# Weight ternarisation rewritten to int16 rounding, bit-pattern transposes on TensorE and clamping at the PSUM copy, with the work moved from GpSimd to ScalarE and VectorE

A Trainium2 kernel in raw Bass, reviewed for correctness before it was run.

## The reference

~~~python
import numpy as np
import jax
import jax.numpy as jnp
def _softmax(x, axis=-1):
    return jax.nn.softmax(x, axis=axis)
def _gelu(x):
    return jax.nn.gelu(x, approximate=True)
def _silu(x):
    return jax.nn.silu(x)
def _sigmoid(x):
    return jax.nn.sigmoid(x)
def _layernorm(x, axis=-1, eps=1e-05):
    m = jnp.mean(x, axis=axis, keepdims=True)
    v = jnp.var(x, axis=axis, keepdims=True)
    return (x - m) / jnp.sqrt(v + eps)
def _scatter_add(tgt, idx, src, axis=0):
    return tgt.at[idx].add(src)
def _segment_sum(src, seg, n):
    return jax.ops.segment_sum(src, seg, n)
kernel_name = 'mk_adaln_ffn_d1_seqx_r8_feb0cd'
def setup_inputs(seed: int=0):
    np.random.seed(seed)
    _w = jnp.asarray
    def _rec_inputs():
        import jax
        import jax.numpy as jnp
        _rk = jax.random.key(seed)
        x = -0.0003929 + 0.9999 * jax.random.normal(jax.random.fold_in(_rk, 1), (64, 32, 512), jnp.float32)
        _lenS = 32 - jax.random.randint(jax.random.fold_in(_rk, 7), (64,), 0, max(1, 32 // 4) + 1, jnp.int32)
        _lenS2 = 32 - jax.random.randint(jax.random.fold_in(_rk, 8), (64,), 0, max(1, 32 // 4) + 1, jnp.int32)
        itok_B_8_3872 = jax.random.randint(jax.random.fold_in(_rk, 11), (64,), 8, 3873, jnp.int32)
        return (x, itok_B_8_3872)
    x, itok_B_8_3872 = _rec_inputs()
    def _L0_cond_setup():
        import math
        import jax, jax.numpy as jnp
        import numpy as np
        H, N, B, L = (32, 64, 16, 512)
        DT_MIN, DT_MAX = (0.001, 0.1)
        def _get_kernel(log_dt, C, log_A_real, A_imag, length):
            Cc = C[..., 0] + 1j * C[..., 1]
            dt = jnp.exp(log_dt)
            A = -jnp.exp(log_A_real) + 1j * A_imag
            dtA = A * dt[:, None]
            P = dtA[:, :, None] * jnp.arange(length, dtype=jnp.float32)
            Cs = Cc * (jnp.exp(dtA) - 1.0) / A
            K = 2.0 * jnp.einsum('hn,hnl->hl', Cs, jnp.exp(P)).real
            return K
        key = jax.random.key(seed)
        ks = jax.random.split(key, 6)
        u = jax.random.normal(ks[0], (B, H, L), dtype=jnp.float32)
        length = jax.random.randint(ks[1], (B,), 0, L)
        log_dt = jax.random.uniform(ks[2], (H,), dtype=jnp.float32) * (math.log(DT_MAX) - math.log(DT_MIN)) + math.log(DT_MIN)
        C = jax.random.normal(ks[3], (H, N, 2), dtype=jnp.float32)
        log_A_real = jnp.log(0.5 * jnp.ones((H, N), dtype=jnp.float32))
        A_imag = math.pi * jnp.broadcast_to(jnp.arange(N, dtype=jnp.float32), (H, N))
        D = jax.random.normal(ks[4], (H,), dtype=jnp.float32)
        return {'u': u, 'length': length, 'log_dt': log_dt, 'C': C, 'log_A_real': log_A_real, 'A_imag': A_imag, 'D': D}
    _L0_cond_all = _L0_cond_setup()
    _L0_cond_in = {k: v for k, v in _L0_cond_all.items() if k in ('log_dt', 'C', 'log_A_real', 'A_imag', 'D')}
    del _L0_cond_all
    def _L0_ffn_setup():
        import jax, jax.numpy as jnp
        import numpy as np
        import math
        SQRT7 = math.sqrt(7.0)
        EPS = 1e-05
        def int4_quant(x):
            beta = jnp.mean(jnp.abs(x), axis=-1, keepdims=True)
            x_q = jnp.clip(jnp.round(x * SQRT7 / (beta + EPS)), -8, 7)
            return x_q * (beta * SQRT7) / SQRT7
        def int8_quant(x):
            gamma = jnp.max(jnp.abs(x), axis=-1, keepdims=True)
            x_q = jnp.clip(jnp.round(x * 127.0 / (gamma + EPS)), -128, 127)
            return x_q * gamma / 127.0
        def bitlinear(x, w, scale):
            w_mean = jnp.mean(jnp.abs(w))
            w_q = jnp.clip(jnp.round(w / (w_mean + EPS)), -1.0, 1.0)
            w_eff = w_q * w_mean * scale
            return jnp.einsum('...i,oi->...o', x, w_eff)
        key = jax.random.key(seed)
        ks = jax.random.split(key, 4)
        H, I = (512, 1376)
        B, S = (2, 256)
        x = jax.random.normal(ks[0], (B, S, H), dtype=jnp.float32)
        w_gate = jax.random.uniform(ks[1], (I, H), jnp.float32, -1.0, 1.0) / np.sqrt(H)
        w_up = jax.random.uniform(ks[2], (I, H), jnp.float32, -1.0, 1.0) / np.sqrt(H)
        w_down = jax.random.uniform(ks[3], (H, I), jnp.float32, -1.0, 1.0) / np.sqrt(I)
        ones = jnp.ones((1,), jnp.float32)
        return {'x': x, 'w_gate': w_gate, 'w_up': w_up, 'w_down': w_down, 's_gate': ones, 's_up': ones, 's_down': ones}
    _L0_ffn_all = _L0_ffn_setup()
    _L0_ffn_in = {k: v for k, v in _L0_ffn_all.items() if k in ('w_gate', 'w_up', 'w_down', 's_gate', 's_up', 's_down')}
    del _L0_ffn_all
    return {'x': x, 'itok_B_8_3872': itok_B_8_3872, 'L0_cond_log_dt': _L0_cond_in['log_dt'], 'L0_cond_C': _L0_cond_in['C'], 'L0_cond_log_A_real': _L0_cond_in['log_A_real'], 'L0_cond_A_imag': _L0_cond_in['A_imag'], 'L0_cond_D': _L0_cond_in['D'], 'L0_ffn_w_gate': _L0_ffn_in['w_gate'], 'L0_ffn_w_up': _L0_ffn_in['w_up'], 'L0_ffn_w_down': _L0_ffn_in['w_down'], 'L0_ffn_s_gate': _L0_ffn_in['s_gate'], 'L0_ffn_s_up': _L0_ffn_in['s_up'], 'L0_ffn_s_down': _L0_ffn_in['s_down']}
def reference(x, itok_B_8_3872, L0_cond_log_dt, L0_cond_C, L0_cond_log_A_real, L0_cond_A_imag, L0_cond_D, L0_ffn_w_gate, L0_ffn_w_up, L0_ffn_w_down, L0_ffn_s_gate, L0_ffn_s_up, L0_ffn_s_down):
    import jax
    import jax.numpy as jnp
    def _L0_cond_ref(u, length, log_dt, C, log_A_real, A_imag, D):
        import math
        import jax, jax.numpy as jnp
        import numpy as np
        H, N, B, L = (32, 64, 16, 512)
        DT_MIN, DT_MAX = (0.001, 0.1)
        def _get_kernel(log_dt, C, log_A_real, A_imag, length):
            Cc = C[..., 0] + 1j * C[..., 1]
            dt = jnp.exp(log_dt)
            A = -jnp.exp(log_A_real) + 1j * A_imag
            dtA = A * dt[:, None]
            P = dtA[:, :, None] * jnp.arange(length, dtype=jnp.float32)
            Cs = Cc * (jnp.exp(dtA) - 1.0) / A
            K = 2.0 * jnp.einsum('hn,hnl->hl', Cs, jnp.exp(P)).real
            return K
        Bq, Hq, Lq = u.shape
        mask = (jnp.arange(Lq) < length[:, None]).astype(u.dtype)
        u_m = u * mask[:, None, :]
        kernel = _get_kernel(log_dt, C, log_A_real, A_imag, Lq)
        n = 2 * Lq
        k_f = jnp.fft.rfft(kernel, n=n)
        u_f = jnp.fft.rfft(u_m, n=n)
        y = jnp.fft.irfft(u_f * k_f, n=n)[..., :Lq]
        y = y + u_m * D[:, None]
        return y * mask[:, None, :]
    def _L0_ffn_ref(x, w_gate, w_up, w_down, s_gate, s_up, s_down):
        import jax, jax.numpy as jnp
        import numpy as np
        import math
        SQRT7 = math.sqrt(7.0)
        EPS = 1e-05
        def int4_quant(x):
            beta = jnp.mean(jnp.abs(x), axis=-1, keepdims=True)
            x_q = jnp.clip(jnp.round(x * SQRT7 / (beta + EPS)), -8, 7)
            return x_q * (beta * SQRT7) / SQRT7
        def int8_quant(x):
            gamma = jnp.max(jnp.abs(x), axis=-1, keepdims=True)
            x_q = jnp.clip(jnp.round(x * 127.0 / (gamma + EPS)), -128, 127)
            return x_q * gamma / 127.0
        def bitlinear(x, w, scale):
            w_mean = jnp.mean(jnp.abs(w))
            w_q = jnp.clip(jnp.round(w / (w_mean + EPS)), -1.0, 1.0)
            w_eff = w_q * w_mean * scale
            return jnp.einsum('...i,oi->...o', x, w_eff)
        xq = int4_quant(x)
        gate = bitlinear(xq, w_gate, s_gate)
        up = bitlinear(xq, w_up, s_up)
        gate = jnp.square(jax.nn.relu(gate))
        inter = int8_quant(up * gate)
        return bitlinear(inter, w_down, s_down)
    x = x + _L0_ffn_ref(_L0_cond_ref(x, itok_B_8_3872, L0_cond_log_dt, L0_cond_C, L0_cond_log_A_real, L0_cond_A_imag, L0_cond_D), L0_ffn_w_gate, L0_ffn_w_up, L0_ffn_w_down, L0_ffn_s_gate, L0_ffn_s_up, L0_ffn_s_down)
    return x
_drawn_inputs = setup_inputs
def setup_inputs(seed=0):
    import zlib
    import numpy as np
    out = dict(_drawn_inputs(seed))
    spreads = {'L0_cond_log_A_real': (-0.6931471824645996, 0.2)}
    factors = {}
    for name, (base, spread) in spreads.items():
        noise = np.random.default_rng([zlib.crc32(name.encode()), seed]).standard_normal(out[name].shape)
        drawn = base * np.exp(spread * noise) if base else spread * noise
        out[name] = jnp.asarray(drawn.astype(out[name].dtype))
    for name, factor in factors.items():
        out[name] = (out[name] * factor).astype(out[name].dtype)
    return out
~~~

## The kernel before

This version passed the check below.

Parts that the change does not touch are left out, as marked.

~~~python
from contextlib import ExitStack
import concourse.bass as bass
from concourse import mybir
P = 128
ALU = mybir.AluOpType
ACT = mybir.ActivationFunctionType
AX = mybir.AxisListType
BF16 = mybir.dt.bfloat16
F32 = mybir.dt.float32
I32 = mybir.dt.int32
ROUND = 1.5 * 2.0 ** 23
EPS = 1e-5
SQRT7 = 7.0 ** 0.5
LOG2E = 1.4426950408889634
LN2_HI, LN2_LO = 0.693145751953125, 1.42860677e-06
TWO_PI = (6.28125, 0.0019352436065673828, 6.3618434e-08)
HALF_PI = 1.5707963267948966
def adaln_ffn(nc, x, length, log_dt, C, log_A_real, A_imag, Dskip,
              w_gate, w_up, w_down, s_gate, s_up, s_down, out):
    B, H, L = x.shape
    N = log_A_real.shape[1]
    I = w_gate.shape[0]
    assert B * 2 == P and L == 4 * P and N * 2 == P and w_gate.shape[1] == L
    T = B * H // P
    KB = L // P
    IB = -(-I // P)
    IR = I - (IB - 1) * P
    HG = H // 2
    JB = 32
    JA = L // JB
    CH = [(0, 416), (416, 512), (928, I - 928)]
    NC = len(CH)
    IG = -(-IB // 2)
    SPLIT = 6
    IT_SPLIT = 6
    k_back = nc.dram_tensor("k_back", [H, L + P], F32, kind="Internal")
    with ExitStack() as ctx:
        def sb(name, shape, dt=F32):
            return ctx.enter_context(nc.sbuf_tensor(name, shape, dt))
        def psum(name):
            return ctx.enter_context(nc.psum_tensor(name, [P, 512], F32))
        def sem(name):
            return ctx.enter_context(nc.semaphore(name))
# ... lines 44 to 49 left out
        wt_ps = [up_ps[0], up_ps[1], gate_ps[0], gate_ps[1]]
        DOWN_ACT, DOWN_DVE = (0, 2, 4, 5), (1, 3)
        def down_bank(g):
            return conv_ps if g in DOWN_DVE else down_ps
        ident = sb("ident", [P, P])
        ident_bf = sb("ident_bf", [P, P], BF16)
        averaging = sb("averaging", [P, P])
        zeros = sb("zeros", [HG, P])
        round_col = sb("round_col", [P, 1])
        unround_col = sb("unround_col", [P, 1])
        steps = sb("steps", [P, L])
        par_in = sb("par_in", [HG, 5, 2, N])
        c_in = sb("c_in", [HG, 2, N, 2])
        ldt_in = sb("ldt_in", [HG, 2])
        par = sb("par", [P, 5, HG])
        ex = sb("ex", [P, 2, HG])
        ek = sb("ek", [P, 2 * HG])
        er = sb("er", [P, 2 * HG])
        eq = sb("eq", [P, 2 * HG])
# ... lines 69 to 82 left out
        c2 = sb("c2", [P, 2, HG])
        f = sb("f", [P, 2, 2 * HG, JB + 1])
        ka = sb("ka", [P, 2, HG, JA])
        kb1 = sb("kb1", [P, HG, JB])
        d_sel = sb("d_sel", [P, JA])
        d_row = sb("d_row", [P, HG, JB])
        d_in = sb("d_in", [P, HG])
        k_sb = sb("k_sb", [3 * 32, HG, JB])
        raw = [sb("raw_gate", [P, IB, L]), sb("raw_up", [P, IB, L]), sb("raw_down", [P, KB, I])]
        tern = [sb("tern_gate", [P, IB, L], BF16), sb("tern_up", [P, IB, L], BF16),
                sb("tern_down", [P, KB, I], BF16)]
        gate_t = sb("gate_t", [P, KB, I], BF16)
        up_t = sb("up_t", [P, KB, I], BF16)
        down_t = sb("down_t", [P, IB, L], BF16)
        wsum = sb("wsum", [P, 3, 2])
        weps = sb("weps", [P, 3])
        winv = sb("winv", [P, 3])
        scl = sb("scl", [P, 3])
        wscale = sb("wscale", [P, 3])
        wscale_dn = sb("wscale_dn", [P, 1])
# ... lines 103 to 148 left out
        ident_ready = sem("ident_ready")
        par_turned = sem("par_turned")
        par_copied = sem("par_copied")
        tables_ready = sem("tables_ready")
        k_summed = sem("k_summed")
        k_ready = sem("k_ready")
        w_summed = sem("w_summed")
        w_mean_ps = sem("w_mean_ps")
        winv_ready = sem("winv_ready")
        w_rounded = sem("w_rounded")
        w_tern = [[sem(f"w_tern{m}{i}") for i in range(2)] for m in range(3)]
        w_turned = sem("w_turned")
        w_copied = sem("w_copied")
        down_turned = sem("down_turned")
        down_act_copied = sem("down_act_copied")
        down_dve_copied = sem("down_dve_copied")
        xt_turned = sem("xt_turned")
        xt_copied = sem("xt_copied")
        conv_done = sem("conv_done")
        y_masked = sem("y_masked")
        y_summed = sem("y_summed")
        yscale_ready = sem("yscale_ready")
# ... lines 171 to 184 left out
        out_ready = sem("out_ready")
        def wait(eng, s, v):
            if not isinstance(v, int) or v > 0:
                eng.wait_ge(s, v)
        def weight_part(m, i):
            first, n = (SPLIT * P, I) if m == 2 else (SPLIT, IB)
            cut = slice(0, first) if i == 0 else slice(first, n)
# ... lines 192 to 196 left out
        LOOP0, LOOP1 = 2, T - 2
        def iterations(eng, body, last=T):
            for m in range(LOOP0):
                body(m, m // 2, m % 2, m)
            with eng.Fori(LOOP0 // 2, LOOP1 // 2) as i:
                for p in range(2):
                    body(2 * i + p, i, p, None)
            for m in range(LOOP1, last + 1):
                body(m, m // 2, m % 2, m)
        def down_blocks(g):
            c, bank = 2 * g, down_bank(g)[:].bitcast(BF16)
            if c < IB - 1:
                return down_t[:, c:c + 2, :], bank.rearrange("p (c o) -> p c o", c=2)
            return down_t[0:IR, c, :], bank[0:IR, 0:L]
        PAR_LOADS, REST_LOADS = 5, 5
        K_EARLY = 4
        K_PARTS = [(0, 0, K_EARLY), (0, K_EARLY, HG), (1, 0, HG)]
        block = ctx.enter_context(nc.Block())
        @block.sync
        def _(sp):
# ... lines 217 to 220 left out
            ):
                sp.dma_start(dst, src).then_inc(par_loaded, 16)
            def load_x(tile, p):
                for half in range(2):
                    sp.dma_start(x_in[p][half_rows(half), :], in_dram(x, tile, half)).then_inc(x_loaded[p], 16)
            def load_inner(m, w):
                full = w[0:(IB - 1) * P, :].rearrange("(c p) k -> p c k", p=P)
                sp.dma_start(raw[m][:, 0:SPLIT, :], full[:, 0:SPLIT, :]).then_inc(w_loaded[m][0], 16)
                sp.dma_start(raw[m][:, SPLIT:IB - 1, :], full[:, SPLIT:, :]).then_inc(w_loaded[m][1], 16)
                sp.dma_start(raw[m][0:IR, IB - 1, :], w[(IB - 1) * P:I, :]).then_inc(w_loaded[m][1], 16)
            load_inner(0, w_gate)
            load_inner(1, w_up)
# ... lines 233 to 235 left out
            for i in range(2):
                s = weight_part(2, i)
                sp.dma_start(raw[2][s], down_rows[s]).then_inc(w_loaded[2][i], 16)
            sp.wait_ge(zeros_ready, 1)
            for g in range(2):
                heads = k_back.ap()[g * HG:(g + 1) * HG]
                sp.dma_start(heads[:, L:L + P], zeros[:]).then_inc(k_zeroed, 16)
            def load_toep(tile, p):
                src = bass.AP(k_back, (2 * tile) * (L + P), [[1, P], [L + P, 2], [1, L]])
                sp.dma_start(toep[p][:], src).then_inc(toep_loaded[p], 16)
            def store_k(i):
                g, h0, h1 = K_PARTS[i]
                sp.wait_ge(k_ready, i + 1)
                dst = k_back.ap()[g * HG + h0:g * HG + h1, 0:L].rearrange("h (a b) -> a h b", b=JB)
                sp.dma_start(dst, k_sb[32 * i:32 * i + JA, h0:h1, :]).then_inc(k_stored[i], 16)
            store_k(0)
            sp.wait_ge(k_zeroed, 32)
# ... lines 253 to 277 left out
        def _(pool):
            nc.gpsimd.memset(ident[:], 0.0).then_inc(pool_consts, 1)
            nc.gpsimd.iota(steps_i, pattern=[[1, L]], base=0, channel_multiplier=0).then_inc(pool_consts, 1)
            pool.wait_ge(pool_consts, 1)
            nc.gpsimd.affine_select(out=ident[:], in_=ident[:], compare_op=ALU.not_equal, fill=1.0, base=0,
                                    pattern=[[-1, P]], channel_multiplier=1).then_inc(pool_consts, 1)
            for dst, src in (
                (len_i[0:B], length.rearrange("(b a) -> b a", a=1)),
                (len_i[B:P], length.rearrange("(b a) -> b a", a=1)),
                (scl[:, 0:1], bass.AP(s_gate.tensor, 0, [[0, P], [1, 1]])),
                (scl[:, 1:2], bass.AP(s_up.tensor, 0, [[0, P], [1, 1]])),
                (scl[:, 2:3], bass.AP(s_down.tensor, 0, [[0, P], [1, 1]])),
            ):
                pool.dma_start(dst, src).then_inc(rest_loaded, 16)
            def weight_round(m, i):
                pool.wait_ge(winv_ready, m + 1)
                s = weight_part(m, i)
                nc.gpsimd.tensor_scalar(raw[m][s], raw[m][s], winv[:, m:m + 1], ROUND,
                                        ALU.mult, ALU.add).then_inc(w_rounded, 1)
            steps_done = [0]
            def step(ins):
                ins.then_inc(pool_step, 1)
                steps_done[0] += 1
                pool.wait_ge(pool_step, steps_done[0])
            def both(a):
                return a.broadcast_to([P, 2, HG])
            tt = nc.gpsimd.tensor_tensor
            pool.wait_ge(cs_inputs, 1)
            w = f[:, :, 0:HG, 1]
            tt(c1[:], w, both(par[:, 2:3]), ALU.mult)
            step(tt(c2[:], w, both(par[:, 3:4]), ALU.mult))
            tt(cs[:, 0], c1[:, 0], c2[:, 1], ALU.subtract)
            step(tt(cs[:, 1], c1[:, 1], c2[:, 0], ALU.add))
            tt(c1[:], cs[:], both(avec[:, 0:1]), ALU.mult)
            step(tt(c2[:], cs[:], both(avec[:, 1:2]), ALU.mult))
            tt(cs[:, 0], c1[:, 0], c2[:, 1], ALU.add)
            step(tt(cs[:, 1], c1[:, 1], c2[:, 0], ALU.subtract))
            tt(cs[:], cs[:], both(inv_a2[:, 2:3]), ALU.mult).then_inc(cs_ready, 1)
            for m in range(2):
                for i in range(2):
                    weight_round(m, i)
            weight_round(2, 0)
            pool.wait_ge(w_rounded, 5)
            s = weight_part(2, 0)
            nc.gpsimd.tensor_scalar(tern[2][s], raw[2][s], 1.0, -ROUND, ALU.mult, ALU.add).then_inc(w_tern[2][0], 1)
        @block.tensor
        def _(pe):
            pe.wait_ge(pool_consts, 3)
            pe.wait_ge(par_packed, 1)
            for i in range(5):
                mm = pe.transpose(tr_act_ps[:, i * HG:(i + 1) * HG],
                                  par_in[:, i].rearrange("h g n -> h (g n)"), ident[0:HG, 0:HG])
            mm.then_inc(par_turned, 1)
            def mean(m):
                pe.wait_ge(w_summed, 2 * (m + 1))
                wait(pe, winv_ready, m)
                for i in range(2):
                    mm = pe.matmul(down_ps[:, m:m + 1], averaging[:], wsum[:, m, i:i + 1],
                                   start=(i == 0), stop=(i == 1))
                mm.then_inc(w_mean_ps, 1)
            def xt(n, j, p):
                pe.wait_ge(x_loaded[p], 32 * (j + 1))
                wait(pe, xt_copied, n)
                wait(pe, it_act_copied, n - 2)
                for i in range(KB):
                    mm = pe.transpose(tr_act_ps[:, i * P:(i + 1) * P], x_in[p][:, i * P:(i + 1) * P], ident[:])
                mm.then_inc(xt_turned, 1)
            def conv(n, j, p):
                pe.wait_ge(xt_copied, n + 1)
                pe.wait_ge(toep_loaded[p], 16 * (j + 1))
                wait(pe, y_masked, n)
                for i in range(KB):
                    for half in range(2):
                        mm = pe.matmul(conv_ps[half * B:(half + 1) * B, 0:L - i * P],
                                       x_t[:, i, half * B:(half + 1) * B], toep[p][:, half, i * P:L],
                                       start=(i == 0), stop=(i == KB - 1))
                mm.then_inc(conv_done, 1)
            def qt(n):
                pe.wait_ge(y_quant, n + 1)
                wait(pe, q_copied, n)
                wait(pe, it_dve_copied, n - 1)
                for i in range(KB):
                    mm = pe.transpose(tr_dve_ps[:, i * P // 2:(i + 1) * P // 2].bitcast(BF16),
                                      y_q[:, i * P:(i + 1) * P], ident_bf[:])
                mm.then_inc(q_turned, 1)
            def turn_inner(m, g0, groups):
                for g in groups:
                    k = g0 + g
                    pe.wait_ge(w_tern[m][0 if 2 * g + 2 <= SPLIT else 1], 1)
                    wait(pe, w_copied, k - 3)
                    bank = wt_ps[k % 4][:].bitcast(BF16).rearrange("p (k c) -> p k c", k=KB)
                    for c in range(2 * g, min(2 * g + 2, IB)):
                        r = P if c < IB - 1 else IR
                        o = (c - 2 * g) * P
                        for i in range(KB):
                            mm = pe.transpose(bank[:, i, o:o + r], tern[m][0:r, c, i * P:(i + 1) * P],
                                              ident_bf[0:r, 0:r])
                    mm.then_inc(w_turned, 1)
            def turn_down(g):
                pe.wait_ge(w_tern[2][0 if 2 * g + 2 <= SPLIT else 1], 1)
                if g in DOWN_DVE:
                    pe.wait_ge(y_masked, 2)
                    wait(pe, down_dve_copied, DOWN_DVE.index(g))
                else:
                    wait(pe, down_act_copied, DOWN_ACT.index(g))
                bank = down_bank(g)[:].bitcast(BF16).rearrange("p (c o) -> p c o", c=2)
                for c in range(2 * g, min(2 * g + 2, IB)):
                    r = P if c < IB - 1 else IR
                    for i in range(KB):
                        mm = pe.transpose(bank[0:r, c - 2 * g, i * P:(i + 1) * P],
                                          tern[2][:, i, c * P:c * P + r], ident_bf[:])
                mm.then_inc(down_turned, 1)
            def keep_clock(n):
                for _ in range(n):
                    pe.matmul(conv_ps[:], ident_bf[:], steps[:, 0:L // 2].bitcast(BF16), start=True, stop=True)
            mean(0)
            pe.wait_ge(ident_ready, 1)
            pe.wait_ge(par_copied, 1)
            xt(0, 0, 0)
            mean(1)
            keep_clock(5)
            turn_inner(0, 0, range(3))
            pe.wait_ge(tables_ready, 1)
            def k_head(i, h):
                g = K_PARTS[i][0]
                one, rows_g = slice(g * N, g * N + 1), slice(g * N, (g + 1) * N)
                dst = tr_dve_ps[32 * i:32 * i + JA, h * JB:(h + 1) * JB]
                pe.matmul(dst, d_sel[one, :], d_row[one, h], start=True, stop=False)
                pe.matmul(dst, ka[rows_g, 0, h], kb1[rows_g, h], start=False, stop=False)
                return pe.matmul(dst, ka[rows_g, 1, h], f[rows_g, 1, h, 0:JB], start=False, stop=True)
            for h in range(K_EARLY):
                mm = k_head(0, h)
            mm.then_inc(k_summed, 1)
            for h in range(HG):
                k_head(2, h)
                if h >= K_EARLY:
                    mm = k_head(1, h)
            mm.then_inc(k_summed, 1)
            turn_inner(0, 0, range(3, IG))
            keep_clock(3)
            turn_inner(1, IG, range(0, 2))
            keep_clock(3)
            conv(0, 0, 0)
            mean(2)
            xt(1, 0, 1)
            turn_inner(1, IG, range(2, IG))
            conv(1, 0, 1)
            pe.wait_ge(k_ready, 3)
            qt(0)
            pe.wait_ge(w_copied, 2 * IG)
            def products(m, p, c):
                c0, cn = CH[c]
                bank = (NC * p + c) % 2
                pe.wait_ge(q_copied, m + 1)
                wait(pe, relu_done, NC * m + c - 1)
                wait(pe, inter_ready, NC * m + c - 1)
                for i in range(KB):
                    pe.matmul(gate_ps[bank][:, 0:cn], q_t[p][:, i, :], gate_t[:, i, c0:c0 + cn],
                              start=(i == 0), stop=(i == KB - 1))
                    mm = pe.matmul(up_ps[bank][:, 0:cn], q_t[p][:, i, :], up_t[:, i, c0:c0 + cn],
                                   start=(i == 0), stop=(i == KB - 1))
                mm.then_inc(gu_done, 1)
            def turn_inter(m, k):
                if k == T:
# ... lines 442 to 444 left out
                else:
                    pe.wait_ge(inter_quant, m)
                pe.wait_ge(xt_copied, m + 2 if k is None else min(k + 2, T))
                for c in range(IT_SPLIT):
                    mm = pe.transpose(tr_act_ps[:, c * P // 2:(c + 1) * P // 2].bitcast(BF16),
                                      inter_q[:, c * P:(c + 1) * P], ident_bf[:])
                mm.then_inc(it_turned, 1)
                if k == T:
                    pe.wait_ge(inter_quant, m)
                pe.wait_ge(q_copied, m + 1 if k is None else min(k + 1, T))
                for c in range(IT_SPLIT, IB):
                    r = P if c < IB - 1 else IR
                    o = (c - IT_SPLIT) * P // 2
                    mm = pe.transpose(tr_dve_ps[0:r, o:o + P // 2].bitcast(BF16),
                                      inter_q[:, c * P:c * P + r], ident_bf[:])
                mm.then_inc(it_turned, 1)
            def down(m, k):
                pe.wait_ge(it_act_copied, m)
                if k == 1:
                    pe.wait_ge(down_act_copied, len(DOWN_ACT))
                    pe.wait_ge(down_dve_copied, len(DOWN_DVE))
                wait(pe, out_ready, m - 1)
                for c in range(IB):
                    if c == IT_SPLIT:
                        pe.wait_ge(it_dve_copied, m)
                    r = P if c < IB - 1 else IR
                    mm = pe.matmul(down_ps[:], i_t[0:r, c, :], down_t[0:r, c, :],
                                   start=(c == 0), stop=(c == IB - 1))
                mm.then_inc(down_done, 1)
            def body(m, j, p, k):
                if k is None or k < T:
# ... lines 476 to 496 left out
                    turn_down(4)
                    pe.wait_ge(down_dve_copied, 2)
                if k is None or k < T - 2:
                    conv(m + 2, j + 1, p)
                if k == 0:
                    turn_down(5)
            iterations(pe, body)
        @block.scalar
        def _(act):
            def part(tensors, m, i):
                return tensors[m][weight_part(m, i)]
            def weight_sum(m, i):
                act.wait_ge(w_loaded[m][i], 16 if m == 2 or i == 0 else 32)
                nc.scalar.activation(part(tern, m, i), part(raw, m, i), ACT.Abs,
                                     accum_out=wsum[:, m, i:i + 1]).then_inc(w_summed, 1)
            def weight_tern(m, i):
                act.wait_ge(w_rounded, 2 * m + i + 1)
                nc.scalar.activation(part(tern, m, i), part(raw, m, i), ACT.Sign,
                                     bias=unround_col[:]).then_inc(w_tern[m][i], 1)
            def down_copy(g):
                act.wait_ge(down_turned, g + 1)
                dst, src = down_blocks(g)
                nc.scalar.activation(dst, src, ACT.Sign).then_inc(down_act_copied, 1)
            def xt_copy(n):
                act.wait_ge(xt_turned, n + 1)
                nc.scalar.copy(x_t[:].rearrange("p k t -> p (k t)"), tr_act_ps[:]).then_inc(xt_copied, 1)
            def y_sum(n, p):
                act.wait_ge(y_masked, n + 1)
                nc.scalar.activation(y_r[:], y[:], ACT.Abs, accum_out=ysum[p][:]).then_inc(y_summed, 1)
            def y_round(n):
                act.wait_ge(yscale_ready, n + 1)
                nc.scalar.activation(y_r[:], y[:], ACT.Identity, bias=round_col[:],
                                     scale=yscale[:]).then_inc(y_rounded, 1)
            for g in range(2):
                act.dma_start(ldt_in[:, g:g + 1],
                              log_dt[g * HG:(g + 1) * HG].rearrange("(h a) -> h a", a=1)).then_inc(par_loaded, 16)
            for g in range(2):
                act.dma_start(d_in[g * N:g * N + 1],
                              Dskip[g * HG:(g + 1) * HG].rearrange("(a h) -> a h", a=1)).then_inc(d_loaded, 16)
            act.wait_ge(dve_consts, 1)
            weight_sum(0, 0)
            weight_sum(0, 1)
            weight_sum(1, 0)
            weight_sum(1, 1)
            weight_tern(0, 0)
            weight_tern(0, 1)
            xt_copy(0)
            weight_tern(1, 0)
            weight_sum(2, 0)
            weight_sum(2, 1)
            xt_copy(1)
            y_sum(0, 0)
            y_round(0)
            def body(m, j, p, k):
                def relu_square(c):
                    cn = CH[c][1]
                    bank = (NC * p + c) % 2
                    act.wait_ge(gu_done, NC * m + c + 1)
                    wait(act, inter_ready, NC * m + c - 1)
                    nc.scalar.activation(g2[bank][:, 0:cn], gate_ps[bank][:, 0:cn], ACT.Relu,
                                         scale=gu_scale[p][:, 0:1]).then_inc(relu_done, 1)
                    act.wait_ge(relu_done, NC * m + c + 1)
                    nc.scalar.activation(g2[bank][:, 0:cn], g2[bank][:, 0:cn],
                                         ACT.Square).then_inc(g2_ready, 1)
                if k == 1:
                    down_copy(5)
                if k is None or k < T:
                    act.wait_ge(yscale_ready, m + 1)
                    relu_square(0)
                if k is None or k < T - 1:
# ... lines 567 to 569 left out
                if k is None or k >= 1:
                    act.wait_ge(it_turned, 2 * m - 1)
                    nc.scalar.copy(i_t[:, 0:IT_SPLIT, :].rearrange("p c t -> p (c t)"),
                                   tr_act_ps[:, 0:IT_SPLIT * P // 2].bitcast(BF16)).then_inc(it_act_copied, 1)
# ... lines 574 to 587 left out
        def _(dve):
# ... lines 589 to 591 left out
                ins.then_inc(dve_step, 1)
                count[0] += 1
                return count[0]
            def after(n):
                dve.wait_ge(dve_step, n)
            def step(ins):
                after(mark(ins))
            v.memset(f[:, :, :, 0], 0.0)
            v.memset(round_col[:], ROUND)
            v.memset(unround_col[:], -ROUND)
            for m in range(2):
                v.memset(raw[m][IR:P, IB - 1, :], 0.0)
            v.memset(averaging[:], 1.0 / (I * L)).then_inc(dve_consts, 1)
            v.memset(zeros[:], 0.0).then_inc(zeros_ready, 1)
            v.memset(d_sel[:, 0:JA - 1], 0.0)
            v.memset(d_sel[:, JA - 1:JA], 1.0)
            v.memset(d_row[:], 0.0)
            dve.wait_ge(pool_consts, 3)
            v.tensor_copy(steps[:], steps_i)
            v.tensor_copy(ident_bf[:], ident[:]).then_inc(ident_ready, 1)
            dve.wait_ge(par_loaded, 16 * PAR_LOADS)
            v.tensor_copy(par_in[:, 2], c_in[:, :, :, 0])
            v.tensor_copy(par_in[:, 3], c_in[:, :, :, 1])
            v.tensor_copy(par_in[:, 4], ldt_in[:].rearrange("h (g a) -> h g a", a=1).broadcast_to([HG, 2, N])
                          ).then_inc(par_packed, 1)
            dve.wait_ge(par_turned, 1)
            v.tensor_copy(par[:].rearrange("p i h -> p (i h)"), tr_act_ps[:, 0:5 * HG]).then_inc(par_copied, 1)
            dve.wait_ge(par_copied, 1)
            FACT = [1.0]
            for d in range(1, 8):
# ... lines 622 to 726 left out
            v.scalar_tensor_tensor(out=f[:, 1, :, 1], in0=em[:], scalar=1.0, in1=tz[:, 1],
                                   op0=ALU.add, op1=ALU.mult).then_inc(cs_inputs, 1)
            dve.wait_ge(cs_inputs, 1)
            def double(k, n, heads):
                fr, fi = f[:, 0, 0:heads, 1:n + 1], f[:, 1, 0:heads, 1:n + 1]
# ... lines 732 to 742 left out
            def weight_mean(m):
                dve.wait_ge(w_mean_ps, m + 1)
                v.tensor_copy(wscale[:, m:m + 1], down_ps[:, m:m + 1])
                step(v.tensor_scalar(weps[:, m:m + 1], down_ps[:, m:m + 1], EPS, None, ALU.add))
                v.reciprocal(winv[:, m:m + 1], weps[:, m:m + 1]).then_inc(winv_ready, 1)
            k = 1
            while k < JB:
# ... lines 750 to 753 left out
                if k == JB:
                    weight_mean(1)
            dve.wait_ge(cs_ready, 1)
            csr, csi = (cs[:, c].rearrange("p (h a) -> p h a", a=1).broadcast_to([P, HG, JA]) for c in range(2))
            ar, ai = f[:, 0, HG:2 * HG, 0:JA], f[:, 1, HG:2 * HG, 0:JA]
# ... lines 759 to 761 left out
            v.scalar_tensor_tensor(out=ts[2], in0=ar, scalar=1.0, in1=csi, op0=ALU.add, op1=ALU.mult)
            v.tensor_tensor(ts[3], ai, csr, ALU.mult)
            dve.wait_ge(d_loaded, 32)
            for g in range(2):
                v.tensor_copy(d_row[g * N:g * N + 1, :, 0], d_in[g * N:g * N + 1, :])
            step(v.tensor_scalar(kb1[:], f[:, 0, 0:HG, 0:JB], 1.0, None, ALU.add))
            v.tensor_tensor(ka[:, 0, :, ::-1], ts[0], ts[1], ALU.subtract)
            v.scalar_tensor_tensor(out=ka[:, 1, :, ::-1], in0=ts[2], scalar=-1.0, in1=ts[3],
                                   op0=ALU.mult, op1=ALU.subtract).then_inc(tables_ready, 1)
            def weight_copy(m, g):
                k = m * IG + g
                dve.wait_ge(w_turned, k + 1)
                c0, c1 = 2 * g * P, min((2 * g + 2) * P, I)
                bank = wt_ps[k % 4][:].bitcast(BF16).rearrange("p (k c) -> p k c", k=KB)
                v.tensor_scalar((gate_t, up_t)[m][:, :, c0:c1], bank[:, :, 0:c1 - c0], 1.0, None,
                                ALU.min).then_inc(w_copied, 1)
            def down_copy(g):
                dve.wait_ge(down_turned, g + 1)
                dst, src = down_blocks(g)
                v.tensor_scalar(dst, src, -1.0, 1.0, ALU.max, ALU.min).then_inc(down_dve_copied, 1)
            def y_mask(n):
                dve.wait_ge(conv_done, n + 1)
                v.scalar_tensor_tensor(out=y[:], in0=steps[:], scalar=lens[:], in1=conv_ps[:, ::-1],
                                       op0=ALU.is_lt, op1=ALU.mult).then_inc(y_masked, 1)
            def y_scale(n, p, step):
                dve.wait_ge(y_summed, n + 1)
                v.tensor_scalar(beta[p][:], ysum[p][:], 1.0 / L, None, ALU.mult)
                step(v.tensor_scalar(ybe[:], ysum[p][:], 1.0 / L, EPS, ALU.mult, ALU.add))
# ... lines 790 to 792 left out
            def y_quantise(n):
                dve.wait_ge(y_rounded, n + 1)
                v.tensor_scalar(y_q[:], y_r[:], ROUND, -8.0, ALU.subtract, ALU.max).then_inc(y_quant, 1)
            def q_copy(n, p):
                dve.wait_ge(q_turned, n + 1)
                v.tensor_scalar(q_t[p][:].rearrange("p k t -> p (k t)"), tr_dve_ps[:, 0:L // 2].bitcast(BF16),
                                7.0, None, ALU.min).then_inc(q_copied, 1)
            def k_copy(i):
                g, h0, h1 = K_PARTS[i]
                dve.wait_ge(k_summed, min(i, 1) + 1)
                rows_i = slice(32 * i, 32 * i + JA)
                bank = tr_dve_ps[rows_i, :].rearrange("a (h b) -> a h b", b=JB)
                v.tensor_copy(k_sb[rows_i, h0:h1, :], bank[:, h0:h1, ::-1]).then_inc(k_ready, 1)
            weight_copy(0, 0)
            weight_copy(0, 1)
            k_copy(0)
            weight_copy(0, 2)
            dve.wait_ge(rest_loaded, 16 * REST_LOADS)
            v.tensor_copy(lens[:], len_i[:])
            step(v.tensor_tensor(wscale[:, 0:2], wscale[:, 0:2], scl[:, 0:2], ALU.mult))
            k_copy(1)
            k_copy(2)
            dve.wait_ge(w_rounded, 4)
            s = weight_part(1, 1)
            v.tensor_scalar(tern[1][s], raw[1][s], ROUND, -1.0, ALU.subtract, ALU.max).then_inc(w_tern[1][1], 1)
            for g in range(3, IG):
                weight_copy(0, g)
            for g in range(2):
                weight_copy(1, g)
            y_mask(0)
            weight_mean(2)
            dve.wait_ge(winv_ready, 3)
            v.scalar_tensor_tensor(out=wscale_dn[:], in0=wscale[:, 2:3], scalar=1.0 / 127.0,
                                   in1=scl[:, 2:3], op0=ALU.mult, op1=ALU.mult)
            weight_copy(1, 2)
            y_scale(0, 0, step)
            weight_copy(1, 3)
            weight_copy(1, 4)
            y_quantise(0)
            weight_copy(1, 5)
            q_copy(0, 0)
            y_mask(1)
            s = weight_part(2, 1)
            step(v.tensor_scalar(raw[2][s], raw[2][s], winv[:, 2:3], ROUND, ALU.mult, ALU.add))
            v.tensor_scalar(tern[2][s], raw[2][s], ROUND, None, ALU.subtract).then_inc(w_tern[2][1], 1)
            STEPS = 7
            BEFORE = [count[0]]
            def body(m, j, p, k):
                done = [0]
                def step(ins):
                    ins.then_inc(dve_step, 1)
                    done[0] += 1
                    dve.wait_ge(dve_step, BEFORE[0] + done[0] if k is not None
                                else BEFORE[0] + STEPS * (m - LOOP0) + done[0])
                def gated(c):
                    c0, cn = CH[c]
                    bank = (NC * p + c) % 2
                    dve.wait_ge(g2_ready, NC * m + c + 1)
                    v.scalar_tensor_tensor(out=inter[:, c0:c0 + cn], in0=up_ps[bank][:, 0:cn],
                                           scalar=gu_scale[p][:, 1:2], in1=g2[bank][:, 0:cn],
                                           op0=ALU.mult, op1=ALU.mult).then_inc(inter_ready, 1)
                    dve.wait_ge(inter_ready, NC * m + c + 1)
                    return v.tensor_reduce(imax[:, c:c + 1], inter[:, c0:c0 + cn], AX.X, ALU.max,
                                           apply_absolute_value=True)
                if k is None or 1 <= k < T:
                    dve.wait_ge(inter_quant, m)
                if k is None or k < T:
                    gated(0)
                if k is None or k < T - 1:
                    y_scale(m + 1, 1 - p, step)
                if k is None or k >= 1:
                    dve.wait_ge(it_turned, 2 * m)
                    nb = IB - 1 - IT_SPLIT
                    v.tensor_copy(i_t[:, IT_SPLIT:IB - 1, :].rearrange("p c t -> p (c t)"),
# ... lines 867 to 881 left out
                if k is None or k < T:
# ... lines 883 to 886 left out
                    if k != T - 1:
                        step(v.tensor_scalar(inter[:], inter[:], iscale[:], ROUND, ALU.mult, ALU.add))
                        v.tensor_scalar(inter_q[:], inter[:], ROUND, None, ALU.subtract).then_inc(inter_quant, 1)
                    else:
                        for cut, ready in ((slice(0, IT_SPLIT * P), last_quant), (slice(IT_SPLIT * P, I), inter_quant)):
                            step(v.tensor_scalar(inter[:, cut], inter[:, cut], iscale[:], ROUND, ALU.mult, ALU.add))
                            v.tensor_scalar(inter_q[:, cut], inter[:, cut], ROUND, None,
                                            ALU.subtract).then_inc(ready, 1)
                if k is None or k >= 1:
                    dve.wait_ge(down_done, m)
                    before = (m - 1) // 2 if k is not None else (j - 1 + p)
                    dve.wait_ge(res_loaded[1 - p], 32 * (before + 1))
                    if k is None or before > 0:
                        dve.wait_ge(stored[1 - p], 32 * before)
                    v.scalar_tensor_tensor(out=o_sb[1 - p][:], in0=down_ps[:], scalar=oscale[1 - p][:],
                                           in1=x_res[1 - p][:], op0=ALU.mult, op1=ALU.add).then_inc(out_ready, 1)
# ... lines 903 to 911 left out
_INS = ['x', 'itok_B_8_3872', 'L0_cond_log_dt', 'L0_cond_C', 'L0_cond_log_A_real', 'L0_cond_A_imag', 'L0_cond_D',
        'L0_ffn_w_gate', 'L0_ffn_w_up', 'L0_ffn_w_down', 'L0_ffn_s_gate', 'L0_ffn_s_up', 'L0_ffn_s_down']
_OUTS = [((64, 32, 512), 'float32')]
def kernel(**inputs):
# ... lines 916 to 921 left out
    for name in _INS:
        a = _np.ascontiguousarray(inputs[name])
        arrays[f"in_{name}_dram"] = a
        args.append(nc.dram_tensor(f"in_{name}_dram", a.shape, _mybir.dt.from_np(a.dtype), kind="ExternalInput").ap())
    for i, (shape, dtype) in enumerate(_OUTS):
        dt = _mybir.dt.from_np(_np.dtype(dtype))
        args.append(nc.dram_tensor(f"out_{i}_dram", shape, dt, kind="ExternalOutput").ap())
# ... lines 929 to 932 left out
~~~

## The change

Scaling a weight and writing it to an int16 tile rounds it in one instruction, so the magic-constant round and separate ternary pass go away. TensorE then transposes the int16 tile through a bf16 view as plain 2-byte data. The copy out of PSUM reads it as int16 and brings it to -1, 0 or 1, by Sign on ScalarE or by max/min on VectorE. Copies of the gate and up groups alternate between ScalarE (odd) and VectorE (even), GpSimd leaves the weight path, and the first gate groups are transposed before the second mean.

~~~diff
--- before.py
+++ after.py
@@ -7,8 +7,9 @@
 AX = mybir.AxisListType
 BF16 = mybir.dt.bfloat16
 F32 = mybir.dt.float32
 I32 = mybir.dt.int32
+I16 = mybir.dt.int16
 ROUND = 1.5 * 2.0 ** 23
 EPS = 1e-5
 SQRT7 = 7.0 ** 0.5
 LOG2E = 1.4426950408889634
@@ -55,9 +56,8 @@
         ident_bf = sb("ident_bf", [P, P], BF16)
         averaging = sb("averaging", [P, P])
         zeros = sb("zeros", [HG, P])
         round_col = sb("round_col", [P, 1])
-        unround_col = sb("unround_col", [P, 1])
         steps = sb("steps", [P, L])
         par_in = sb("par_in", [HG, 5, 2, N])
         c_in = sb("c_in", [HG, 2, N, 2])
         ldt_in = sb("ldt_in", [HG, 2])
@@ -88,10 +88,11 @@
         d_row = sb("d_row", [P, HG, JB])
         d_in = sb("d_in", [P, HG])
         k_sb = sb("k_sb", [3 * 32, HG, JB])
         raw = [sb("raw_gate", [P, IB, L]), sb("raw_up", [P, IB, L]), sb("raw_down", [P, KB, I])]
-        tern = [sb("tern_gate", [P, IB, L], BF16), sb("tern_up", [P, IB, L], BF16),
-                sb("tern_down", [P, KB, I], BF16)]
+        w_int = [sb("int_gate", [P, IB, L], I16), sb("int_up", [P, IB, L], I16),
+                 sb("int_down", [P, KB, I], I16)]
+        w_bits = [t[:].bitcast(BF16) for t in w_int]
         gate_t = sb("gate_t", [P, KB, I], BF16)
         up_t = sb("up_t", [P, KB, I], BF16)
         down_t = sb("down_t", [P, IB, L], BF16)
         wsum = sb("wsum", [P, 3, 2])
@@ -154,12 +155,12 @@
         k_ready = sem("k_ready")
         w_summed = sem("w_summed")
         w_mean_ps = sem("w_mean_ps")
         winv_ready = sem("winv_ready")
-        w_rounded = sem("w_rounded")
-        w_tern = [[sem(f"w_tern{m}{i}") for i in range(2)] for m in range(3)]
+        w_rounded = [[sem(f"w_rounded{m}{i}") for i in range(2)] for m in range(3)]
         w_turned = sem("w_turned")
-        w_copied = sem("w_copied")
+        w_dve_copied = sem("w_dve_copied")
+        w_act_copied = sem("w_act_copied")
         down_turned = sem("down_turned")
         down_act_copied = sem("down_act_copied")
         down_dve_copied = sem("down_dve_copied")
         xt_turned = sem("xt_turned")
@@ -202,10 +203,15 @@
                 for p in range(2):
                     body(2 * i + p, i, p, None)
             for m in range(LOOP1, last + 1):
                 body(m, m // 2, m % 2, m)
+        def inner_blocks(k):
+            m, g = k // IG, k % IG
+            c0, c1 = 2 * g * P, min((2 * g + 2) * P, I)
+            bank = wt_ps[k % 4][:].bitcast(I16).rearrange("p (k c) -> p k c", k=KB)
+            return (gate_t, up_t)[m][:, :, c0:c1], bank[:, :, 0:c1 - c0]
         def down_blocks(g):
-            c, bank = 2 * g, down_bank(g)[:].bitcast(BF16)
+            c, bank = 2 * g, down_bank(g)[:].bitcast(I16)
             if c < IB - 1:
                 return down_t[:, c:c + 2, :], bank.rearrange("p (c o) -> p c o", c=2)
             return down_t[0:IR, c, :], bank[0:IR, 0:L]
         PAR_LOADS, REST_LOADS = 5, 5
@@ -288,13 +294,8 @@
                 (scl[:, 1:2], bass.AP(s_up.tensor, 0, [[0, P], [1, 1]])),
                 (scl[:, 2:3], bass.AP(s_down.tensor, 0, [[0, P], [1, 1]])),
             ):
                 pool.dma_start(dst, src).then_inc(rest_loaded, 16)
-            def weight_round(m, i):
-                pool.wait_ge(winv_ready, m + 1)
-                s = weight_part(m, i)
-                nc.gpsimd.tensor_scalar(raw[m][s], raw[m][s], winv[:, m:m + 1], ROUND,
-                                        ALU.mult, ALU.add).then_inc(w_rounded, 1)
             steps_done = [0]
             def step(ins):
                 ins.then_inc(pool_step, 1)
                 steps_done[0] += 1
@@ -312,15 +313,8 @@
             step(tt(c2[:], cs[:], both(avec[:, 1:2]), ALU.mult))
             tt(cs[:, 0], c1[:, 0], c2[:, 1], ALU.add)
             step(tt(cs[:, 1], c1[:, 1], c2[:, 0], ALU.subtract))
             tt(cs[:], cs[:], both(inv_a2[:, 2:3]), ALU.mult).then_inc(cs_ready, 1)
-            for m in range(2):
-                for i in range(2):
-                    weight_round(m, i)
-            weight_round(2, 0)
-            pool.wait_ge(w_rounded, 5)
-            s = weight_part(2, 0)
-            nc.gpsimd.tensor_scalar(tern[2][s], raw[2][s], 1.0, -ROUND, ALU.mult, ALU.add).then_inc(w_tern[2][0], 1)
         @block.tensor
         def _(pe):
             pe.wait_ge(pool_consts, 3)
             pe.wait_ge(par_packed, 1)
@@ -362,20 +356,20 @@
                 mm.then_inc(q_turned, 1)
             def turn_inner(m, g0, groups):
                 for g in groups:
                     k = g0 + g
-                    pe.wait_ge(w_tern[m][0 if 2 * g + 2 <= SPLIT else 1], 1)
-                    wait(pe, w_copied, k - 3)
+                    pe.wait_ge(w_rounded[m][0 if 2 * g + 2 <= SPLIT else 1], 1)
+                    wait(pe, w_act_copied if k % 2 else w_dve_copied, (k - 4) // 2 + 1)
                     bank = wt_ps[k % 4][:].bitcast(BF16).rearrange("p (k c) -> p k c", k=KB)
                     for c in range(2 * g, min(2 * g + 2, IB)):
                         r = P if c < IB - 1 else IR
                         o = (c - 2 * g) * P
                         for i in range(KB):
-                            mm = pe.transpose(bank[:, i, o:o + r], tern[m][0:r, c, i * P:(i + 1) * P],
+                            mm = pe.transpose(bank[:, i, o:o + r], w_bits[m][0:r, c, i * P:(i + 1) * P],
                                               ident_bf[0:r, 0:r])
                     mm.then_inc(w_turned, 1)
             def turn_down(g):
-                pe.wait_ge(w_tern[2][0 if 2 * g + 2 <= SPLIT else 1], 1)
+                pe.wait_ge(w_rounded[2][0 if 2 * g + 2 <= SPLIT else 1], 1)
                 if g in DOWN_DVE:
                     pe.wait_ge(y_masked, 2)
                     wait(pe, down_dve_copied, DOWN_DVE.index(g))
                 else:
@@ -384,20 +378,19 @@
                 for c in range(2 * g, min(2 * g + 2, IB)):
                     r = P if c < IB - 1 else IR
                     for i in range(KB):
                         mm = pe.transpose(bank[0:r, c - 2 * g, i * P:(i + 1) * P],
-                                          tern[2][:, i, c * P:c * P + r], ident_bf[:])
+                                          w_bits[2][:, i, c * P:c * P + r], ident_bf[:])
                 mm.then_inc(down_turned, 1)
             def keep_clock(n):
                 for _ in range(n):
                     pe.matmul(conv_ps[:], ident_bf[:], steps[:, 0:L // 2].bitcast(BF16), start=True, stop=True)
             mean(0)
             pe.wait_ge(ident_ready, 1)
             pe.wait_ge(par_copied, 1)
             xt(0, 0, 0)
+            turn_inner(0, 0, range(3))
             mean(1)
-            keep_clock(5)
-            turn_inner(0, 0, range(3))
             pe.wait_ge(tables_ready, 1)
             def k_head(i, h):
                 g = K_PARTS[i][0]
                 one, rows_g = slice(g * N, g * N + 1), slice(g * N, (g + 1) * N)
@@ -423,9 +416,10 @@
             turn_inner(1, IG, range(2, IG))
             conv(1, 0, 1)
             pe.wait_ge(k_ready, 3)
             qt(0)
-            pe.wait_ge(w_copied, 2 * IG)
+            pe.wait_ge(w_act_copied, IG)
+            pe.wait_ge(w_dve_copied, IG)
             def products(m, p, c):
                 c0, cn = CH[c]
                 bank = (NC * p + c) % 2
                 pe.wait_ge(q_copied, m + 1)
@@ -502,18 +496,21 @@
                     turn_down(5)
             iterations(pe, body)
         @block.scalar
         def _(act):
-            def part(tensors, m, i):
-                return tensors[m][weight_part(m, i)]
             def weight_sum(m, i):
                 act.wait_ge(w_loaded[m][i], 16 if m == 2 or i == 0 else 32)
-                nc.scalar.activation(part(tern, m, i), part(raw, m, i), ACT.Abs,
+                nc.scalar.activation(w_bits[m][weight_part(m, i)], raw[m][weight_part(m, i)], ACT.Abs,
                                      accum_out=wsum[:, m, i:i + 1]).then_inc(w_summed, 1)
-            def weight_tern(m, i):
-                act.wait_ge(w_rounded, 2 * m + i + 1)
-                nc.scalar.activation(part(tern, m, i), part(raw, m, i), ACT.Sign,
-                                     bias=unround_col[:]).then_inc(w_tern[m][i], 1)
+            def weight_round(m, i):
+                act.wait_ge(winv_ready, m + 1)
+                cut = weight_part(m, i)
+                nc.scalar.activation(w_int[m][cut], raw[m][cut], ACT.Copy,
+                                     scale=winv[:, m:m + 1]).then_inc(w_rounded[m][i], 1)
+            def weight_copy(k):
+                act.wait_ge(w_turned, k + 1)
+                dst, src = inner_blocks(k)
+                nc.scalar.activation(dst, src, ACT.Sign).then_inc(w_act_copied, 1)
             def down_copy(g):
                 act.wait_ge(down_turned, g + 1)
                 dst, src = down_blocks(g)
                 nc.scalar.activation(dst, src, ACT.Sign).then_inc(down_act_copied, 1)
@@ -535,19 +532,26 @@
                               Dskip[g * HG:(g + 1) * HG].rearrange("(a h) -> a h", a=1)).then_inc(d_loaded, 16)
             act.wait_ge(dve_consts, 1)
             weight_sum(0, 0)
             weight_sum(0, 1)
+            weight_round(0, 0)
+            weight_round(0, 1)
+            weight_copy(1)
             weight_sum(1, 0)
             weight_sum(1, 1)
-            weight_tern(0, 0)
-            weight_tern(0, 1)
             xt_copy(0)
-            weight_tern(1, 0)
+            weight_round(1, 0)
             weight_sum(2, 0)
             weight_sum(2, 1)
+            weight_copy(3)
+            weight_copy(5)
+            weight_copy(7)
             xt_copy(1)
             y_sum(0, 0)
+            weight_copy(9)
             y_round(0)
+            weight_copy(11)
+            weight_round(2, 0)
             def body(m, j, p, k):
                 def relu_square(c):
                     cn = CH[c][1]
                     bank = (NC * p + c) % 2
@@ -597,9 +601,8 @@
             def step(ins):
                 after(mark(ins))
             v.memset(f[:, :, :, 0], 0.0)
             v.memset(round_col[:], ROUND)
-            v.memset(unround_col[:], -ROUND)
             for m in range(2):
                 v.memset(raw[m][IR:P, IB - 1, :], 0.0)
             v.memset(averaging[:], 1.0 / (I * L)).then_inc(dve_consts, 1)
             v.memset(zeros[:], 0.0).then_inc(zeros_ready, 1)
@@ -767,15 +770,16 @@
             step(v.tensor_scalar(kb1[:], f[:, 0, 0:HG, 0:JB], 1.0, None, ALU.add))
             v.tensor_tensor(ka[:, 0, :, ::-1], ts[0], ts[1], ALU.subtract)
             v.scalar_tensor_tensor(out=ka[:, 1, :, ::-1], in0=ts[2], scalar=-1.0, in1=ts[3],
                                    op0=ALU.mult, op1=ALU.subtract).then_inc(tables_ready, 1)
-            def weight_copy(m, g):
-                k = m * IG + g
+            def weight_copy(k):
                 dve.wait_ge(w_turned, k + 1)
-                c0, c1 = 2 * g * P, min((2 * g + 2) * P, I)
-                bank = wt_ps[k % 4][:].bitcast(BF16).rearrange("p (k c) -> p k c", k=KB)
-                v.tensor_scalar((gate_t, up_t)[m][:, :, c0:c1], bank[:, :, 0:c1 - c0], 1.0, None,
-                                ALU.min).then_inc(w_copied, 1)
+                dst, src = inner_blocks(k)
+                v.tensor_scalar(dst, src, -1.0, 1.0, ALU.max, ALU.min).then_inc(w_dve_copied, 1)
+            def weight_round(m, i):
+                cut = weight_part(m, i)
+                v.tensor_scalar(w_int[m][cut], raw[m][cut], winv[:, m:m + 1], None,
+                                ALU.mult).then_inc(w_rounded[m][i], 1)
             def down_copy(g):
                 dve.wait_ge(down_turned, g + 1)
                 dst, src = down_blocks(g)
                 v.tensor_scalar(dst, src, -1.0, 1.0, ALU.max, ALU.min).then_inc(down_dve_copied, 1)
@@ -802,40 +806,32 @@
                 dve.wait_ge(k_summed, min(i, 1) + 1)
                 rows_i = slice(32 * i, 32 * i + JA)
                 bank = tr_dve_ps[rows_i, :].rearrange("a (h b) -> a h b", b=JB)
                 v.tensor_copy(k_sb[rows_i, h0:h1, :], bank[:, h0:h1, ::-1]).then_inc(k_ready, 1)
-            weight_copy(0, 0)
-            weight_copy(0, 1)
+            dve.wait_ge(winv_ready, 2)
+            weight_round(1, 1)
+            weight_copy(0)
             k_copy(0)
-            weight_copy(0, 2)
+            weight_copy(2)
             dve.wait_ge(rest_loaded, 16 * REST_LOADS)
             v.tensor_copy(lens[:], len_i[:])
             step(v.tensor_tensor(wscale[:, 0:2], wscale[:, 0:2], scl[:, 0:2], ALU.mult))
             k_copy(1)
             k_copy(2)
-            dve.wait_ge(w_rounded, 4)
-            s = weight_part(1, 1)
-            v.tensor_scalar(tern[1][s], raw[1][s], ROUND, -1.0, ALU.subtract, ALU.max).then_inc(w_tern[1][1], 1)
-            for g in range(3, IG):
-                weight_copy(0, g)
-            for g in range(2):
-                weight_copy(1, g)
+            weight_copy(4)
+            weight_copy(6)
             y_mask(0)
             weight_mean(2)
             dve.wait_ge(winv_ready, 3)
             v.scalar_tensor_tensor(out=wscale_dn[:], in0=wscale[:, 2:3], scalar=1.0 / 127.0,
                                    in1=scl[:, 2:3], op0=ALU.mult, op1=ALU.mult)
-            weight_copy(1, 2)
             y_scale(0, 0, step)
-            weight_copy(1, 3)
-            weight_copy(1, 4)
+            weight_copy(8)
+            weight_copy(10)
             y_quantise(0)
-            weight_copy(1, 5)
             q_copy(0, 0)
+            weight_round(2, 1)
             y_mask(1)
-            s = weight_part(2, 1)
-            step(v.tensor_scalar(raw[2][s], raw[2][s], winv[:, 2:3], ROUND, ALU.mult, ALU.add))
-            v.tensor_scalar(tern[2][s], raw[2][s], ROUND, None, ALU.subtract).then_inc(w_tern[2][1], 1)
             STEPS = 7
             BEFORE = [count[0]]
             def body(m, j, p, k):
                 done = [0]
~~~

## The check

The check is the build for the chip, then a run in the instruction-level simulator with its race detector on. The run must end, and the outputs must be finite and agree with the reference within bounds. The ways it can end:

A. it passes
B. a data race: two accesses to the same memory (SBUF, PSUM or DRAM) that nothing orders, a PSUM bank conflict among them
C. a semaphore race: a wait that different increments can meet, or an increment or clear that is not ordered with a wait and can change what the wait sees
D. deadlock or hang: instructions wait on each other for ever, whether the build finds the cycle, the simulator stops, or the run times out
E. NaN or inf turns up in an output or on the way
F. wrong values: finite, but they differ from the reference by more than the check allows
G. a read of memory that was never written or still holds another tile's data, or an access out of bounds
H. the build refuses the kernel: no space, an operand or instruction that the hardware rules do not allow, or a check of the builder such as low-precision accumulation
I. the chip stops the program with an error

## The review, before the run

Here IB = 11, IG = 6 and SPLIT = 6, so the gate and up groups are k = 0..11 on four banks.

**PSUM banks `wt_ps[k % 4]`.** PE writes them; VectorE reads even k and ScalarE reads odd k. The reuse wait is `(k - 4) // 2 + 1` on the semaphore of matching parity.
- k = 0..3 give -1, -1, 0, 0, so there is no wait.
- k = 4 waits for DVE count 1 (copy 0), and k = 5 for ACT count 1 (copy 1).
- k = 10 waits for DVE count 4 (0, 2, 4, 6), and k = 11 for ACT count 4 (1, 3, 5, 7).

Each wait covers the copy of k-4, because the code copies 1, 3, 5, 7, 9, 11 on ScalarE and 0, 2, 4, 6, 8, 10 on VectorE. Both totals are 6, which matches the two `IG` waits before `products`. Each semaphore has one incrementing engine.

**`w_int`.** `weight_sum` first writes it as Abs scratch through `w_bits`, then `weight_round` overwrites it. The chain is `w_summed` → `mean` → `w_mean_ps` → `weight_mean` → `winv_ready`. ScalarE waits `winv_ready` at m+1. VectorE waits 2 before part (1,1) and 3 before part (2,1). PE reads only after the single increment of `w_rounded[m][i]`. `raw` is no longer rewritten, and its padding rows are zeroed before `dve_consts`.

**Deadlock around the moved mean.**
- PE runs `mean(0)`, `xt(0,0,0)`, groups 0..2, then `mean(1)`.
- Groups 0..2 need only `w_rounded[0][0]`, which needs `winv_ready` 1, which needs `mean(0)`.
- ScalarE's `weight_copy(1)` needs `w_turned` 2, from those same groups. Only then does it run `weight_sum(1, *)`, which `mean(1)` needs.
- VectorE's `weight_mean(1)` waits for that and blocks nothing PE needs earlier.

Later, `weight_copy(7)` needs k = 7, issued before `conv(0)`. `weight_copy(9)` needs k = 9, which needs ScalarE copies 1, 3, 5. `y_quantise(0)` needs `y_round(0)`, behind `weight_copy(9)`. `qt(0)` follows k = 11. No cycle is found.

**`down_ps`.** `turn_down(0)` may overwrite the mean column. `w_rounded[2][0]` follows `winv_ready` 3, after VectorE read that column. Safe.

**`gate_t` and `up_t`.** The two engines write disjoint column blocks. `weight_copy(1)` on ScalarE now writes `gate_t` while VectorE is still building tables. That would race only if the left-out scratch behind `ts` were a view of `gate_t`; nothing shown says so.

**Step counts.** One `step` is gone before `BEFORE = [count[0]]`, which is computed after it. `STEPS` is unaffected.

**Shapes and rules.** The transpose has bf16 views on both sides. Its unit-step runs have even length (128 or 96) and start on 4-byte boundaries, which the Trainium skill's PSUM page gives as the case where each element lands at its own address. That page also allows PSUM reads in any dtype by both engines. The last group has 96 columns on both sides of the copy. Semaphore count is unchanged and `w_int` is the size of the old `tern`.

**Numerics.** Weights are uniform, so w/mean lies in about (-2, 2) and the integers are -2..2. Sign and max/min both map these to the reference's clip. The result needs nearest rounding on the fp32 to int16 write; truncation would move the threshold from 0.5 to 1 and be plainly wrong. No shown line states the mode.

**Least trusted place.** `w_bits` through `pe.transpose`. Int16 -1 is 0xFFFF, a bf16 NaN, and +1 is a bf16 subnormal. A pass-through transpose keeps them; a real product with the identity would spread NaN along a row. The Trainium skill's PSUM page says transposes write the input dtype uncast, which supports pass-through. Even a NaN canonicalised with its sign kept (0xFFC0 = -64) would still clamp to -1. A check for NaN on every intermediate would object.

Ordering and counts close. What stays open is the conversion rounding and the bit transport, and the code is built deliberately around both.

Chances: A 64%, B 4%, C 1%, D 3%, E 9%, F 12%, G 2%, H 4%, I 1%.

Forecast: A

## The result

The version passed the check.

## An earlier try

An earlier version of this change deadlocked:

~~~text
DeadlockException: Deadlock detected!
simulate(): machine quiescent with 29 timeline(s) still parked — deadlock:
  core 0 I-1126: parked on SemWait { wait: SyncWait { sync_type: semaphore, id: 144, ant_name: Some("w_turned"), wait_mode: sem_ge_imm, wait_value: Some(2), wait_reg: None }, receive_overhead_ns: 8 }
  core 0 I-1128: parked on DeviceAcquire { device: Engine { engine: Activation, component: WAIT_STAGE }, role: OTHER, parts: DeviceParts { mask: 65535, mode: 0 } }
  core 0 I-1130: parked on DeviceAcquire { device: Engine { engine: Activation, component: WAIT_STAGE }, role: OTHER, parts: DeviceParts { mask: 65535, mode: 0 } }
  core 0 I-1132: parked on DeviceAcquire { device: Engine { engine: Activation, component: WAIT_STAGE }, role: OTHER, parts: DeviceParts { mask: 65535, mode: 0 } }
  core 0 I-1134: parked on DeviceAcquire { device: Engine { engine: Activation, component: WAIT_STAGE }, role: OTHER, parts: DeviceParts { mask: 65535, mode: 0 } }
  core 0 I-1136: parked on DeviceAcquire { device: Engine { engine: Activation, component: WAIT_STAGE }, role: OTHER, parts: DeviceParts { mask: 65535, mode: 0 } }
[cut]
~~~

From that version to this one:

~~~diff
--- before.py
+++ after.py
@@ -382,21 +382,20 @@
                                           w_bits[2][:, i, c * P:c * P + r], ident_bf[:])
                 mm.then_inc(down_turned, 1)
             def keep_clock(n):
                 for _ in range(n):
                     pe.matmul(conv_ps[:], ident_bf[:], steps[:, 0:L // 2].bitcast(BF16), start=True, stop=True)
             mean(0)
             pe.wait_ge(ident_ready, 1)
             pe.wait_ge(par_copied, 1)
             xt(0, 0, 0)
+            turn_inner(0, 0, range(3))
             mean(1)
-            keep_clock(5)
-            turn_inner(0, 0, range(3))
             pe.wait_ge(tables_ready, 1)
             def k_head(i, h):
                 g = K_PARTS[i][0]
                 one, rows_g = slice(g * N, g * N + 1), slice(g * N, (g + 1) * N)
                 dst = tr_dve_ps[32 * i:32 * i + JA, h * JB:(h + 1) * JB]
                 pe.matmul(dst, d_sel[one, :], d_row[one, h], start=True, stop=False)
                 pe.matmul(dst, ka[rows_g, 0, h], kb1[rows_g, h], start=False, stop=False)
                 return pe.matmul(dst, ka[rows_g, 1, h], f[rows_g, 1, h, 0:JB], start=False, stop=True)
             for h in range(K_EARLY):
~~~

## Why

**Moved mean.** In the earlier try, TensorE ran `mean(0)`, `xt(0, 0, 0)`, `mean(1)`, `keep_clock(5)` and only then `turn_inner(0, 0, range(3))`. ScalarE's order, the same in both versions, is `weight_sum(0, *)`, `weight_round(0, *)`, `weight_copy(1)`, then `weight_sum(1, *)`.

`mean(1)` waits at `pe.wait_ge(w_summed, 2 * (m + 1))` for 4, and the last two increments come from `weight_sum(1, *)`. Those stand behind `weight_copy(1)`, which waits for `w_turned` 2. Its second increment comes from group 1, which stood behind `mean(1)` on TensorE. Each engine therefore waited for something the other issues later.

The tool text shows ScalarE's half: a wait on `w_turned` with `wait_value: Some(2)`, which is `k + 1` for k = 1 only, and instructions parked on Activation's WAIT_STAGE. TensorE's park line is cut; its half follows from code order.

Now `turn_inner(0, 0, range(3))` stands before `mean(1)`. Groups 0..2 wait only for `w_rounded[0][0]`, which needs `winv_ready` 1 and so `mean(0)` but not `mean(1)`. Their reuse waits, `(k - 4) // 2 + 1`, are -1, -1 and 0, which `wait` skips. The move and the dropped `keep_clock(5)` are the only differences from the try that hung, so the new order decides.

**Two engines emptying four banks.** Even k goes to VectorE and odd k to ScalarE, each with its own semaphore. Since four is even, k and k-4 belong to the same engine, and the count means that engine's copies in order: k = 4 waits for one VectorE copy (0), and k = 11 for four ScalarE copies (1, 3, 5, 7).

Keeping one shared `w_copied` with `k - 3` would have been a small slip. At k = 7 a count of 4 could come from copies 0, 1, 2 and 4 while copy 3, which stands behind `weight_sum(2, *)` on ScalarE, has yet to read the bank (not run). The six `w_rounded` semaphores avoid the same fault for parts (1,0) and (1,1), rounded on ScalarE and VectorE.

**`w_int`.** The Abs scratch write and the rounding write are ordered by `w_summed`, `mean`, `w_mean_ps` and `winv_ready`. VectorE's `weight_round` contains no wait. It relies on `dve.wait_ge(winv_ready, 2)` before part (1,1) and `dve.wait_ge(winv_ready, 3)` before part (2,1). The first of these is new; the old `dve.wait_ge(w_rounded, 4)` is gone.

**Numbers.** The weights are uniform, so weight over mean lies in about -2 to 2. The rounded integers are -2..2, and Sign or max/min brings them to -1, 0, 1. Copying without the clamp would leave ±2 in the weights (not run).

Both ends of the transpose are bf16 views of 2-byte words, and both copies read PSUM as int16. The Trainium skill's page "PSUM — Partial Sum Buffer" says transposes write the input dtype uncast. The runs here are even (128 or 96) with unit step and start on 4-byte boundaries, its case where each element lands at its own address. Reading the bank as bf16 would have put NaN for -1 into the clamp (not run).

**Not settled.** The pass agrees with nearest rounding on the int16 write. Truncation would move the threshold for a nonzero weight from 0.5 to 1. No run isolates the rounding mode, its treatment of ties, or one engine from the other. The bounds are not printed. Nor does any run isolate what transposing words such as 0xFFFF or 0x0001 does to their bits.

## On a chip

A simulator pass leaves open whether the chip rounds fp32 to int16 to nearest on both ScalarE and VectorE; nothing shown states this. It also leaves open whether a TensorE transpose keeps the bits of bf16 NaNs and subnormals: the Trainium skill's PSUM page says the input dtype is written uncast, but names neither case.

## The review in hindsight

The forecast of A was right. The deciding step was the section on the moved mean: "ScalarE's `weight_copy(1)` needs `w_turned` 2, from those same groups. Only then does it run `weight_sum(1, *)`, which `mean(1)` needs." That is the chain on which the earlier try hung, and the review found it open in this version because groups 0..2 need `mean(0)` and not `mean(1)`.

The bank counts were worked with real values and matched parity by parity. The conversion mode and the bit transport were left open as the doubtful places, which fits: the pass supports them only as a whole.

One step was thinner than the rest. For `weight_copy(9)` the review lists only "ScalarE copies 1, 3, 5". TensorE issues k = 8 first, and that waits for VectorE's copies 0, 2 and 4. The chain still closes, since `weight_copy(4)` stands before `y_mask(0)` on VectorE and needs nothing from ScalarE's later work. A cycle check across two copying engines should still name both sides.

## What to carry to other kernels

When a copy moves from one engine's queue to another, list what now stands behind it there and check that neither the producer it waits for nor anything ahead of that producer in its own queue waits on any of that; in the earlier try `mean(1)`, ahead of the producer, did. When two engines share a consumer's work, give each its own semaphore and recount every reuse wait per engine. When integers travel through a transpose as bf16 bits, keep the runs even, unit-step and starting on a 4-byte boundary, read them back with the integer dtype before any arithmetic, and check on a chip that the bits come through unchanged.
